# A change to a kernel

A Trainium2 kernel in raw Bass. Each change is traced through the code before it is run; then its result is given, and at the end why.

## The inputs

From the reference program:

~~~python
kernel_name = 'mk_xattn_ffn_d1_seqx_r4_6f6e0c'
~~~

The reference program's inputs, by name, type and shape:

~~~text
x: float32 [8, 512, 512]
ctx_512: float32 [8, 1601, 128]
L0_xattn_Wq: float32 [512, 512]
L0_xattn_Wkv_expand: float32 [1024, 128]
L0_xattn_Wout: float32 [512, 512]
L0_ffn_router_w: float32 [4096, 512]
L0_ffn_router_b: float32 [4096]
L0_ffn_expert_w: float32 [8, 512, 512]
L0_ffn_expert_b: float32 [8, 512]
~~~

## The kernel

This version passes the check below. Parts that the changes do not touch are left out, as marked.

~~~python
from contextlib import ExitStack
import concourse.bass as bass
from concourse import mybir
ALU = mybir.AluOpType
ACT = mybir.ActivationFunctionType
F32 = mybir.dt.float32
F32R = mybir.dt.float32r
BF16 = mybir.dt.bfloat16
AX_X = mybir.AxisListType.X
P = 128
B, S, H = 8, 512, 512
NH, HD = 16, 32
KC = H // P
QB = S // P
HC = P // HD
NE, O = 8, 512
ND = NE - 1
NT = B * S // P
NB = B * KC
UNITS = QB * 2
LEAD = 3
AHEAD = 3
STACK = 3 * HD
SHIFT_ROWS = 2
STACK_DMAS = 3 * HC // 2
# ... lines 26 to 28 left out
def build(nc, x, ctxT, wqT, wkvT, woT, routerT, router_b, expertT, expert_b, out):
    ctx = ExitStack()
    with ctx:
# ... lines 32 to 48 left out
        ident = keep("ident", [P, P], F32)
# ... lines 50 to 62 left out
        att = Place(keep.at)
# ... lines 64 to 68 left out
        xnT_h = att("xnT_h", [P, KC, S], F32R)
        xnT_l = att("xnT_l", [P, KC, S], F32R)
        ctx_raw = att("ctx_raw", [P, S], F32)
        ctx_h = att("ctx_h", [P, S], F32R)
        ctx_l = att("ctx_l", [P, S], F32R)
        early = (att.at - keep.at) // (4 * KC * O)
        v_sb = att("v_sb", [P, QB, H], F32)
        qk = att("qk", [P, 4, S], F32R)
        QH, QL, KH, KL = range(4)
        qk_st = [att(f"qk_st{i}", [P, 2, HC, S], F32R) for i in range(KC)]
        pT_at = att.at
        pT = [att(f"pT{kb}", [P, HC, S - kb * P], F32) for kb in range(QB)]
        pT_end = att.at
        ones = att("ones", [P, HD], F32)
        free_at = att.at
        nmax = att("nmax", [P, 2, HC * QB], F32)
        nm_h = att("nm_h", [P, P], F32R)
        nm_l = att("nm_l", [P, P], F32R)
# ... lines 87 to 92 stand in the diff
        oT_h = att("oT_h", [P, KC, S], F32R)
        oT_l = att("oT_l", [P, KC, S], F32R)
        wo_h = att("wo_h", [P, KC, H], F32R)
        wo_l = att("wo_l", [P, KC, H], F32R)
# ... lines 97 to 102 stand in the diff
        bias_row = att("bias_row", [P, O], F32, at=rows_at + 8 * O)
        bias_base = att("bias_base", [P, O], F32, at=rows_at + 12 * O)
        neg_expert = att("neg_expert", [P, O], F32, at=xr_at)
        raw = Place(pT_at)
        wq_raw = raw("wq_raw", [P, KC, H], F32)
        wkv_raw = raw("wkv_raw", [P, 2 * H], F32)
        wo_raw = raw("wo_raw", [P, KC, H], F32)
# ... lines 110 to 118 left out
        EARLY = 3
        hole_l = raw_at + slot * ND
        hole_h = raw_at + slot * (NE + ND)
# ... lines 122 to 125 left out
        rows_l = ffn("rows_l", [P, ND - EARLY, 2, O], F32, at=raw_at + slot * (NE + 5) - 4 * O)
        base_l = ffn("base_l", [P, KC, O], F32, at=free_at)
        logits_at = ffn.at
        logits = [ffn(f"logits{i}", [P, ND, O], F32) for i in range(2)]
# ... lines 130 to 136 left out
        second = ffn("second", [P, O], F32)
# ... lines 138 to 151 left out
        lg_all = nc.dram_tensor("lg_all", [NT * P, ND * O], F32, kind="Internal").ap()
        w_fix = nc.dram_tensor("w_fix", [NE, H, O], F32, kind="Internal").ap()
        rows_neg = nc.dram_tensor("rows_neg", [NE, KC * O], F32, kind="Internal").ap()
        rows_less = nc.dram_tensor("rows_less", [ND, O], F32, kind="Internal").ap()
        rows_bias = nc.dram_tensor("rows_bias", [ND, O], F32, kind="Internal").ap()
        hT_all = nc.dram_tensor("hT_all", [NT * P, 2 * H], F32, kind="Internal").ap()
        pairs = [ctx.enter_context(nc.psum_tensor(f"pair{i}", [P, 2, 512], F32)) for i in range(2)]
        ps = [ctx.enter_context(nc.psum_tensor(f"ps{i}", [P, 512], F32)) for i in range(4, 8)]
        s_ps = pairs[0]
        e_ps = pairs[1]
        j_ps = ps[2:4]
        o_ps = ps[0]
        d_ps = ps[1]
        r_ps = d_ps[0:HC * QB, 0:P]
        last_o_ps, last_d_ps = j_ps
        first_x_ps = (j_ps[0], j_ps[1], o_ps, d_ps)
        def first_banks(v):
            if v >= 4:
                return (o_ps if v < 6 else d_ps)[:].rearrange("p (j w) -> p j w", j=2)
            return e_ps if v >= 2 else s_ps
        first_k_ps, first_q_ps = e_ps[:, 0, :], e_ps[:, 1, :]
        l_ps = [pairs[i // 2][:, i % 2, :] for i in range(4)]
        h_ps = ps[0]
        taken_ps = [ps[1][:], ps[2][:]]
        names = """
            const_z const_one const_mask const_r wk_in wv_in wq0_in wq_in wo_in wk_hi wq0_hi wq1_hi wq_hi wv_hi wo_hi wk_lo wq0_lo wq1_lo wq_lo wv_lo wo_lo x0_in x1_in x2_in x_in ctx_in ln_st ln_var ln_rs ln_nm ln_nb xn_ok xT_mm xT_hi xT_lo ctx_split q_mm q_hi q_lo
            k_mm k_hi k_lo first0 first1 second0 second1 stacked0 stacked1 st_ones v_mm v_ok scores negmax turned nm_hi nm_lo rows_in shifted exps causal added pv summed
            logs recips refined o_ok o_hi o_lo wo_mm x1_ok xr_in0 xr_in1 xs_in0 xs_in1 x1_out0 x1_out1
            fw_hi fw_lo prep_in prep_ok prep_out base_in late_in fw_fix fixed fix_erows one_ok xb_in0 xb_in1 ln2_st ln2_var ln2_rs ln2_nm ln2_nb hn_ok
            hT_mm hT_hi hT_lo lg_mm lg_ok lg_first0 lg_first1 lg_first2 lg_out_a lg_out_b lg_out_c lg_out_d lg_in0 lg_in1 top gap_ok th_ok second_ok u_ok w2_ok count first_step c_sum c_half c_ok
            ew_hi ew_lo hT_out0 hT_out1 xe_in0 xe_in1 hT_in0 hT_in1
            y_mm acc y_out
        """.split()
        names += [f"raw{e}_in" for e in range(NE)]
        names += [f"fix{k}_in" for k in range(ND)]
        s = {n: sem(n) for n in names}
        def some(value):
            return not isinstance(value, int) or value > 0
# ... lines 190 to 196 left out
        PER_EXPERT = 3
        FIRST = 3
        FIRST_ORDER = [(0, 0), (0, 1), (1, 0), (1, 1), (0, 2), (1, 2)]
        FIRST_ORDER += [(k, i) for k in range(2, ND) for i in range(FIRST)]
        FIRST_POST = 4
        ROUTED = (NT - 1 - FIRST_POST) * PER_ROUTE
# ... lines 203 to 211 left out
        def expert_pieces(t):
            if t == 0:
                return []
            first = ROUTED + (t - 1) * PER_EXPERT
            return [divmod(w, PIECES) for w in range(first, min(first + PER_EXPERT, FINISHING))]
        def last_sum(i):
            return xr[:, i, :] if i < 2 else o_sb[i - 1][:]
        def f32(ap):
            return ap.bitcast(F32)
# ... lines 221 to 224 left out
        def target(c, v):
            k = v + LEAD
            return 1 + k // UNITS, k % UNITS
# ... lines 228 to 246 left out
        WARMING = (16, 2, 3, 3)
# ... lines 248 to 270 left out
        def out_block(c, v, last):
            for i, (c0, v0) in enumerate(OUT_FIRST_LAST if last else OUT_FIRST):
                chunk = (c - c0) * UNITS + v - v0
# ... lines 274 to 276 left out
        def summed_block(c, v, last):
            step = c * UNITS + v - (0 if last else 1)
            at = out_block(step // UNITS, step % UNITS, last)
# ... lines 280 to 282 left out
        def over_batches(eng, body, epilogue):
            body(0, True, True, True)
            with eng.Fori(1, B - 2) as b:
                body(b, False, True, True)
            body(B - 2, False, True, False)
            body(B - 1, False, False, False)
            epilogue()
        PREPARED = 16 * (2 + KC)
        RAW_BASE = routerT[:, 0, :].rearrange("(c p) o -> p c o", p=P)
        def raw_router(k):
            return routerT[:, k + 1, :].rearrange("(c p) o -> p c o", p=P)
# ... lines 294 to 300 stand in the diff
        FIRST_STEPS = (0, 2, 4, 6, 1, 3, 5, 7)
        STACK_SECOND = ((0, 0), (1, 1), (0, 2), (1, 0), (0, 1), (1, 2), (2, 0), (3, 1), (2, 2), (3, 0), (2, 1), (3, 2))
        def stack_part(queue, n, c, hh, g):
            done = f"{FIRST_STACKS[n] if isinstance(n, int) and n < 2 else 'stacked'}{hh // 2}"
            q, k = ((QH, KH), (QL, KH), (QH, KL))[g]
            queue.dma_start(f32(qk_st[c][g * HD:(g + 1) * HD, :, hh]),
                            f32(heads_of(n)[hh * HD:(hh + 1) * HD, q:k + 1:k - q])).then_inc(s[done], 16)
        def wait_stacked(eng, n, pair):
            if isinstance(n, int) and n < 2:
                eng.wait_ge(s[f"{FIRST_STACKS[n]}{pair}"], 16 * STACK_DMAS)
            else:
                eng.wait_ge(s[f"stacked{pair}"], (n - 1) * (16 * STACK_DMAS))
        FIRST_X = ("x0_in", "x1_in", "x2_in", "x_in")
        KEYS, VALUES = slice(0, H), slice(H, 2 * H)
        CHUNK0, CHUNK1, CHUNKS = slice(0, P), slice(P, 2 * P), slice(2 * P, H)
        WQ_ROWS = wqT.rearrange("(c p) n -> p c n", p=P)
        block = ctx.enter_context(nc.Block())
        @block.sync
        def _(sp):
            for i in range(QB):
                sp.dma_start(xt[:, i, :], x[i * P:(i + 1) * P, :]).then_inc(s[FIRST_X[i]], 16)
            sp.dma_start(ctx_raw[:], ctxT[0:P, :]).then_inc(s["ctx_in"], 16)
            sp.dma_start(wq_raw[:, :, CHUNK0], WQ_ROWS[:, :, CHUNK0]).then_inc(s["wq0_in"], 16)
            sp.dma_start(wq_raw[:, :, P:H], WQ_ROWS[:, :, P:H]).then_inc(s["wq_in"], 16)
            sp.dma_start(wo_raw[:], woT.rearrange("(c p) n -> p c n", p=P)).then_inc(s["wo_in"], 16)
            def rows(n, c):
                sp.wait_ge(s["nm_hi"], n + 1)
                sp.wait_ge(s["nm_lo"], n + 1)
                for k, part in enumerate((nm_h, nm_l)):
                    row = slice(STACK + k, STACK + k + 1)
                    sp.dma_start(f32(qk_st[c][row, 0].rearrange("p h (i q) -> p (h i) q", q=P)),
                                 f32(part[0:HC * QB, :])).then_inc(s["rows_in"], 16)
            def stack(n, c, parts=tuple((hh, g) for hh in range(HC) for g in range(3))):
                sp.wait_ge(s["k_hi"], n + 1)
                sp.wait_ge(s["k_lo"], n + 1)
                sp.wait_ge(s["q_hi"], n + 1)
                sp.wait_ge(s["q_lo"], n + 1)
                for hh, g in parts:
                    stack_part(sp, n, c, hh, g)
            def tokens(ap, b):
                return ap[b * S:(b + 1) * S, :].rearrange("(i p) h -> p i h", p=P)
# ... lines 342 to 344 left out
            def block(ap, b, i):
                return ap[b * S + i * P:b * S + (i + 1) * P, :]
# ... lines 347 to 354 left out
            def body(b, first, more, further):
                for c in range(KC):
# ... lines 357 to 364 left out
                    if not first:
# ... lines 366 to 383 left out
                    if first and c == 1:
                        sp.wait_ge(s["prep_ok"], 3)
                        sp.dma_start(rows_less, neg_row[0:ND, :]).then_inc(s["prep_out"], 16)
                        for a in range(KC):
                            cols = slice(a * O, (a + 1) * O)
                            sp.dma_start(rows_neg[:, cols], neg_expert[0:NE, :]).then_inc(s["prep_out"], 16)
                        sp.dma_start(rows_bias, bias_row[0:ND, :]).then_inc(s["prep_out"], 16)
            def load_corrections(c):
                sp.wait_ge(s["shifted"], (NB - KC + c) * UNITS)
                rows, base, ks, done = ((rows_e, base_e, slice(0, EARLY), s["base_in"]) if c == 2 else
                                        (rows_l, base_l, slice(EARLY, ND), s["late_in"]))
                if c == 2:
                    sp.dma_start(base[:], RAW_BASE).then_inc(done, 16)
                sp.dma_start(rows[:, :, 1, :], spread(rows_less[ks, :])).then_inc(done, 16)
                sp.dma_start(rows[0:1, :, 0, :], rows_bias[ks, :].rearrange("k o -> () k o")).then_inc(done, 16)
                if c == 3:
                    sp.wait_ge(s["summed"], NB - 1)
                    sp.dma_start(base[:], RAW_BASE).then_inc(done, 16)
            def load_block(t, i):
                sp.dma_start(xb[i][:], x1[bass.ds(t * P, P), :]).then_inc(s[f"xb_in{i}"], 16)
            def epilogue():
                sp.wait_ge(s["shifted"], NB * UNITS)
# ... lines 406 to 412 left out
                sp.wait_ge(s["pv"], (NB - 1) * QB + 1)
                sp.dma_start(w_raw[:, ND - 1], raw_router(ND - 1)).then_inc(s[f"fix{ND - 1}_in"], 16)
# ... lines 415 to 442 left out
            def store_logits(t, part, k, tile, a, b):
                sp.wait_ge(s["lg_ok"], t * ND + k)
# ... lines 445 to 486 left out
            for e in range(ND):
                sp.wait_ge(s["lg_mm"], t * ND + e + 1)
# ... lines 489 to 513 left out
        def _(pe):
# ... lines 515 to 532 left out
            def keys(c, b, bank):
# ... lines 534 to 536 left out
                three(pe, bank[:], wkv_h[:, cols], wkv_l[:, cols], ctx_h[:], ctx_l[:], True, True)\
                    .then_inc(s["k_mm"], 1)
            def values(kb, bank=j_ps[0]):
                rows = slice(kb * P, (kb + 1) * P)
                three(pe, bank[:], ctx_h[:, rows], ctx_l[:, rows], wkv_h[:, H:2 * H], wkv_l[:, H:2 * H],
                      True, True)\
                    .then_inc(s["v_mm"], 1)
# ... lines 544 to 549 left out
            def scores(n, c, v, heads=(0, 1), mask=False):
                u = n * UNITS + v
                i, pair = block_of(v), v % 2
                w = (i + 1) * P
                if v < 2 and 0 in heads:
                    wait_stacked(pe, n, pair)
                dst = first_pass_of(v)
                narrow = v >= UNITS - 2
                for j in heads:
                    hh = 2 * pair + j
                    if narrow:
                        pe.wait_ge(s["negmax"], 2 * u - 1 if pair == 0 else 2 * u - 2)
                    elif v == 0:
                        pe.wait_ge(s["negmax"], 2 * u - 2 + 2 * j)
                    else:
                        pe.wait_ge(s["negmax"], 2 * u - 1 + j)
                    mm = pe.matmul(dst[:, j, 0:w], qk_st[c][0:STACK, 0, hh, i * P:w], qk_st[c][0:STACK, 1, hh, 0:w],
                                   start=(j == 0 or not narrow), stop=not mask, skip_group_check=narrow)
                    if not mask:
                        mm.then_inc(s["scores"], 1)
                if narrow:
                    pe.matmul(dst, ident_r[:], mask_r[:].rearrange("p q -> p () q").broadcast_to([P, 2, P]), start=False,
                              stop=True, skip_group_check=True).then_inc(s["scores"], 2)
                elif mask:
                    for j in heads:
                        pe.matmul(dst[:, j, i * P:w], ident_r[:], mask_r[:], start=False, stop=True)\
                            .then_inc(s["scores"], 1)
            def turn_maxima(n, c):
                pe.wait_ge(s["negmax"], (n + 1) * UNITS * 2)
                if some(n - 1):
                    pe.wait_ge(s["refined"], 2 * (n - 1))
                pe.transpose(r_ps, nmax[:, c % 2, :], ident[:]).then_inc(s["turned"], 1)
            def shifted_scores(n, c, v, final=False):
# ... lines 583 to 585 left out
                kb, pair = v // 2, v % 2
                w = S - kb * P
                if v == 0:
                    pe.wait_ge(s["rows_in"], (n + 1) * (16 * SHIFT_ROWS))
                if final and v:
                    if v >= 2:
                        pe.wait_ge(s["exps"], u - 1)
                elif v > UNITS // 2:
                    pe.wait_ge(s["exps"], u - 1)
                elif some(u):
                    pe.wait_ge(s["exps"], u)
                for j in range(2):
                    hh = 2 * pair + j
# ... lines 599 to 604 left out
                mm.then_inc(s["shifted"], 1)
            def values_of(n, c, b, kb):
                pe.wait_ge(s["causal"], n * UNITS + 2 * kb + 2)
                pe.wait_ge(s["v_ok"], b * QB + kb + 1)
# ... lines 609 to 616 left out
                if kb > 0:
                    mm.then_inc(s["pv"], 1)
            def first_sums(n, turned):
                if turned:
                    pe.wait_ge(s["nm_hi"], n + 2)
                    pe.wait_ge(s["nm_lo"], n + 2)
                for hh in range(HC):
                    mm = pe.matmul(d_ps[hh * HD:(hh + 1) * HD, 0:P], ones[:], pT[0][:, hh, 0:P],
                                   start=True, stop=True, tile_position=(0, hh * HD), skip_group_check=True)
                mm.then_inc(s["pv"], 1)
            def other_sums(n):
                pe.wait_ge(s["added"], (n + 1) * ADDS)
                for hh in range(HC):
                    mm = pe.matmul(d_ps[hh * HD:(hh + 1) * HD, P:S], ones[:], acc[:, hh, :],
                                   start=True, stop=True, tile_position=(0, hh * HD), skip_group_check=True)
                mm.then_inc(s["summed"], 1)
            def last_group(kb):
                n, c, b = NB - 1, KC - 1, B - 1
                pe.wait_ge(s["exps"], n * UNITS + 2 * kb + 2)
# ... lines 636 to 638 left out
                for hh in range(HC):
                    h = c * HC + hh
                    pe.matmul(last_o_ps[hh * HD:(hh + 1) * HD, kb * P:S], v_sb[:, kb, h * HD:(h + 1) * HD],
                              pT[kb][:, hh, :], start=(kb == 0), stop=(kb == QB - 1),
                              tile_position=(0, hh * HD), skip_group_check=True)
                for hh in range(HC):
                    mm = pe.matmul(last_d_ps[hh * HD:(hh + 1) * HD, kb * P:S], ones[:], pT[kb][:, hh, :],
                                   start=(kb == 0), stop=(kb == QB - 1), tile_position=(0, hh * HD),
                                   skip_group_check=True)
                mm.then_inc(s["summed" if kb == QB - 1 else "pv"], 1)
# ... lines 649 to 652 left out
            def first_scores(v):
                i, pair = block_of(v), v % 2
# ... lines 655 to 657 left out
                if v == pair:
                    wait_stacked(pe, 0, pair)
                if pair:
                    pe.wait_ge(s["negmax"], v + 1)
                elif v >= 4:
                    pe.wait_ge(s["v_ok"], v // 2 + 1)
                for j in range(2):
                    hh = 2 * pair + j
                    pe.matmul(dst[:, j, 0:w], qk_st[0][0:STACK, 0, hh, i * P:w], qk_st[0][0:STACK, 1, hh, 0:w],
                              start=(j == 0 or not narrow), stop=False, skip_group_check=True)
                if narrow:
                    pe.matmul(dst[:, :, i * P:w], ident_r[:], mask_r[:].rearrange("p q -> p () q").broadcast_to([P, 2, P]),
                              start=False, stop=True, skip_group_check=True).then_inc(s["scores"], 2)
                else:
# ... lines 672 to 681 stand in the diff
                pe.wait_ge(s["xT_hi"], 2 * half + 2)
                pe.wait_ge(s["xT_lo"], 2 * half + 2)
                part = slice(half * 2 * P, (half + 1) * 2 * P)
                for k in range(KC):
                    pe.matmul(first_q_ps[:, part], wq_h[:, k, CHUNK0], xnT_h[:, k, part], start=(half + k == 0), stop=False,
                              skip_group_check=True)
                    pe.matmul(first_q_ps[:, part], wq_h[:, k, CHUNK0], xnT_l[:, k, part], start=False, stop=False,
# ... lines 689 to 693 left out
            for k in range(KC):
                mm = pe.matmul(first_q_ps, wq_l[:, k, CHUNK0], xnT_h[:, k, :], start=False, stop=(k == KC - 1),
                               skip_group_check=True)
            mm.then_inc(s["q_mm"], 1)
            keys(1, 0, j_ps[0])
# ... lines 699 to 703 left out
            keys(2, 0, j_ps[0])
            pe.wait_ge(s["wv_hi"], 1)
            pe.wait_ge(s["wv_lo"], 1)
            values(0, o_ps)
# ... lines 708 to 713 left out
            freed("K", 0)
            freed("Q", 0)
            pe.wait_ge(s["const_r"], 2)
            for v in FIRST_STEPS[0:2]:
                first_scores(v)
            for kb, bank in ((2, o_ps), (3, d_ps)):
                pe.wait_ge(s["v_ok"], kb - 1)
# ... lines 721 to 729 stand in the diff
                held = [("K", b * KC + AHEAD - 1), ("Q", b * KC + AHEAD - 1)]
                def take(bank, task, k):
                    freed(*held[bank])
                    held[bank] = (task, k)
                for c in range(KC):
                    n = b * KC + c
                    ahead = more or c == 0
# ... lines 737 to 744 left out
                    def turn_tokens(i):
                        take(1 - i % 2, "LNT", (b + 1) * QB + i)
                        norm_turn((b + 1) * QB + i, i, j_ps[1 - i % 2])
                    if first and c == 1:
                        pe.wait_ge(s["wo_hi"], 2)
                        pe.wait_ge(s["wo_lo"], 1)
                    for v in range(UNITS):
                        out = not first and out_block(c, v, last) is not None
# ... lines 753 to 755 left out
                        if not masked((c if v else c - 1) % KC, (v - 1) % UNITS, last) and (more or c + g < KC):
                            scores(n + g, (c + g) % KC, vv, (1,))
                        if c == 0 and v in VALUE and not first:
# ... lines 759 to 764 left out
                        if v == SUMMED and not (first and c == 0):
# ... lines 766 to 768 left out
                        if v == key_step(c) and ahead:
                            take(key_bank(c), "K", n + AHEAD)
                            keys((c + AHEAD) % KC, b if c == 0 else b + 1, j_ps[key_bank(c)])
                        if c == 0 and more:
                            for i in TURNED.get(v, ()):
# ... lines 774 to 788 left out
            def epilogue():
                last_group(QB - 1)
                pe.wait_ge(s["exps"], NB * UNITS)
# ... lines 792 to 841 left out
            def route(t, i, more):
                pe.wait_ge(s["hT_hi"], t + 1)
                pe.wait_ge(s["hT_lo"], t + 1)
                for k in range(ND):
                    if k != 3 and some(t * ND + (k - 3 if k > 3 else k - 2)):
                        pe.wait_ge(s["lg_ok"], t * ND + (k - 3 if k > 3 else k - 2))
                    bank = l_ps[k % 4]
# ... lines 849 to 856 left out
            with pe.Fori(2, NT // 2 - 1) as pair:
                t = pair * 2
# ... lines 859 to 862 left out
            def experts(t, i, pair, loading):
                pe.wait_ge(s[f"hT_in{i}"], (pair + 1) * 16)
                for e in range(NE):
                    if loading:
                        pe.wait_ge(s["ew_hi"], e + 1)
                        pe.wait_ge(s["ew_lo"], e + 1)
                        if e < 3:
                            pe.wait_ge(s["lg_ok"], NT * ND - 2 + e)
# ... lines 871 to 878 left out
            with pe.Fori(1, NT // 2 - 1) as pair:
                for i in range(2):
                    experts(pair * 2 + i, i, pair, False)
# ... lines 882 to 884 left out
        def _(act):
            def load_router(k):
                if k == 0:
                    act.wait_ge(s["q_mm"], NB)
                    act.wait_ge(s["k_mm"], NB)
                    act.wait_ge(s["v_mm"], B * QB)
                act.dma_start(w_raw[:, k], raw_router(k)).then_inc(s[f"fix{k}_in"], 16)
            def hi_router(k):
                if k == 0:
                    for pair in range(2):
                        wait_stacked(act, NB - 1, pair)
                act.wait_ge(s["fw_fix"], (k + 1) * FIXES)
                act.activation(w_h[:, k], w_raw[:, k], ACT.Copy).then_inc(s["fw_hi"], 1)
            def hi_weight(dst, src, loaded, done):
                act.wait_ge(s[loaded], 16)
                act.activation(dst, src, ACT.Copy).then_inc(s[done], 1)
            def turned_tokens(g, i, bank):
                act.wait_ge(s["xT_mm"], g + 1)
                act.activation(xnT_h[:, :, i * P:(i + 1) * P], bank[:].rearrange("p (k q) -> p k q", k=KC), ACT.Copy)\
# ... lines 904 to 911 stand in the diff
                    .then_inc(s[name + "_hi"], 1)
            def hi_shift(n):
                act.wait_ge(s["turned"], n + 1)
                if some(n * (16 * SHIFT_ROWS)):
                    act.wait_ge(s["rows_in"], n * (16 * SHIFT_ROWS))
                act.activation(nm_h[0:HC * QB, :], r_ps, ACT.Copy).then_inc(s["nm_hi"], 1)
# ... lines 918 to 922 left out
            def inverse(n, c, totals=d_ps):
                act.wait_ge(s["summed"], n + 1)
# ... lines 925 to 932 left out
            def norm_tokens(g, i):
                act.wait_ge(s["ln_nb"], g + 1 - QB)
                act.activation(xt[:, i, :], xt[:, i, :], ACT.Identity, scale=rstd[:, i:i + 1], bias=nmean[:, i:i + 1])\
                    .then_inc(s["xn_ok"], 1)
            act.preload_act_table_set("natural_log_exp_and_others")
            def shift_ones(k):
                act.activation(qk_st[k][STACK:STACK + SHIFT_ROWS, 1].rearrange("p h s -> p (h s)"),
                               ones[STACK:STACK + SHIFT_ROWS, 0:1].broadcast_to([SHIFT_ROWS, HC * S]), ACT.Copy)\
                    .then_inc(s["st_ones"], 1)
            act.wait_ge(s["const_z"], 8)
            shift_ones(1)
# ... lines 944 to 950 stand in the diff
                act.wait_ge(s["q_hi"], n + 1)
                act.wait_ge(s["q_lo"], n + 1)
                for hh, g in parts:
                    stack_part(act, n, n, hh, g)
            def first_values(kb, bank):
                act.wait_ge(s["v_mm"], kb + 1)
                act.activation(v_sb[:, kb, :], bank[:], ACT.Copy).then_inc(s["v_ok"], 1)
            turned_tokens(0, 0, first_x_ps[0])
            act.wait_ge(s["ctx_in"], 16)
            act.activation(ctx_h[:], ctx_raw[:], ACT.Copy).then_inc(s["ctx_split"], 1)
            hi_weight(wkv_h[:, KEYS], wkv_raw[:, KEYS], "wk_in", "wk_hi")
            turned_tokens(1, 1, first_x_ps[1])
            hi_weight(wq_h[:, :, CHUNK0], wq_raw[:, :, CHUNK0], "wq0_in", "wq0_hi")
            for i in range(2, QB):
# ... lines 965 to 994 stand in the diff
                act.wait_ge(s[name], 1)
            def body(b, first, more, further):
                last = not more
                for c in range(KC):
                    n = b * KC + c
                    ahead = more or c == 0
                    for v in range(UNITS):
                        u = n * UNITS + v
                        kb, pair = v // 2, 2 * (v % 2)
                        if first and c == 0 and v == 2:
                            act.wait_ge(s["wo_lo"], 1)
                        src = (s_ps if v % 2 else e_ps) if last and c == KC - 1 else second_pass_of(v)
                        act.wait_ge(s["shifted"], u + 1)
                        if some(n):
                            act.wait_ge(s["pv"], (n - 1) * QB + kb + 1)
                            act.wait_ge(s["added"], (n - 1) * ADDS + max(v - 1, v % 2 + 1))
                        act.activation(pT[kb][:, pair:pair + 2, :], src[:, :, 0:S - kb * P], ACT.Exp, bias=zero[:])\
                            .then_inc(s["exps"], 1)
                        if c == 0 and v in VALUE and not first:
                            kv = VALUE[v]
                            act.wait_ge(s["v_mm"], b * QB + kv + 1)
                            if some(b):
                                act.wait_ge(s["pv"], (b * KC - 1) * QB + kv + 1)
                            act.activation(v_sb[:, kv, :], j_ps[0][:], ACT.Copy).then_inc(s["v_ok"], 1)
                        if QUERY.get(v) == KC - 1 and ahead:
                            hi_of(n + AHEAD, QH, "q", j_ps[1])
                        if c == 0 and more:
                            for i in TURNED.get(v, ()):
                                turned_tokens((b + 1) * QB + i, i, j_ps[1 - i % 2])
                        if v == key_step(c) and ahead:
                            hi_of(n + AHEAD, KH, "k", j_ps[key_bank(c)])
# ... lines 1026 to 1028 left out
                        if (c, v) in split and not (first and c == 0):
                            d = split[c, v]
                            if first:
                                act.wait_ge(s["prep_out"], PREPARED)
                            hi_outputs(n - c + d, d % KC, b if d >= 0 else b - 1)
                        if v == INVERTED and not (first and c == 0):
# ... lines 1035 to 1037 left out
                        if (c, v) in NORMALISED and further:
                            i = NORMALISED.index((c, v))
                            norm_tokens((b + 2) * QB + i, i)
# ... lines 1041 to 1048 left out
            def hi_block(t, i):
                act.wait_ge(s["hT_mm"], t + 1)
                if t >= FIRST:
                    act.wait_ge(s["lg_mm"], FIRST_ORDER.index((ND - 1, 1)) + 1 if t == FIRST else (t - 1) * ND)
# ... lines 1053 to 1055 left out
            def firsts(t, group):
# ... lines 1057 to 1061 left out
                for j, e in enumerate(es):
# ... lines 1063 to 1065 left out
                    act.wait_ge(s["u_ok"], t * ND + e)
# ... lines 1067 to 1075 left out
            def load_logits(t):
# ... lines 1077 to 1089 left out
                act.dma_start(logits[t % 2][:], logits_of(t, 0, ND)).then_inc(s[f"lg_in{t % 2}"], 16)
# ... lines 1091 to 1110 left out
            def copy_logits(t, k):
                act.wait_ge(s["lg_mm"], t * ND + k + 1)
# ... lines 1113 to 1132 left out
                if t == NT - 1 and k == 2:
                    act.wait_ge(s["lg_ok"], t * ND + 3)
# ... lines 1135 to 1214 left out
        def _(dve):
# ... lines 1216 to 1227 left out
            def block_statistics(b, i):
                if b == 0:
                    dve.wait_ge(s[FIRST_X[i]], 16)
                elif i == 0:
                    dve.wait_ge(s["x_in"], (b + 1) * 16)
                statistics(b * QB + i, i, xt[:, i, :], "ln")
                mean_variance(b * QB + i, i, "ln")
# ... lines 1235 to 1241 left out
            def lo_of(n, part, name, bank):
                dve.wait_ge(s[name + "_hi"], n + 1)
                full, heads = bank, heads_of(n)
                hi = f32(heads[:, part - 1])
                if name == "q":
                    dve.scalar_tensor_tensor(heads[:, part], full[:], SCALE, hi, ALU.mult, ALU.subtract)\
                        .then_inc(s["q_lo"], 1)
                else:
                    dve.tensor_tensor(heads[:, part], full[:], hi, ALU.subtract).then_inc(s["k_lo"], 1)
            def maxima(n, c, v, mask=False):
                u = n * UNITS + v
                i, pair = block_of(v), v % 2
                if v == 0 and some(n - 1):
                    dve.wait_ge(s["turned"], n - 1)
                if mask:
                    at = 2 * pair * QB + i
                    dve.wait_ge(s["scores"], 2 * u + 2)
                    dve.tensor_reduce(nmax[:, c % 2, at:at + QB + 1:QB], first_pass_of(v)[:, :, 0:(i + 1) * P], AX_X, ALU.max,
                                      negate=True).then_inc(s["negmax"], 2)
                for j in range(0 if mask else 2):
                    at = (2 * pair + j) * QB + i
                    dve.wait_ge(s["scores"], 2 * u + 1 + j)
                    row = s_ps[:, j, 0:(i + 1) * P]
                    dve.tensor_tensor_reduce(row, row, future[:, S - (i + 1) * P:S], -1.0, -MASKED, ALU.add, ALU.min,
                                             accum_out=nmax[:, c % 2, at:at + 1]).then_inc(s["negmax"], 1)
            def lo_shift(n):
                dve.wait_ge(s["nm_hi"], n + 1)
                if some(n * (16 * SHIFT_ROWS)):
                    dve.wait_ge(s["rows_in"], n * (16 * SHIFT_ROWS))
                rows = slice(0, HC * QB)
                dve.tensor_tensor(nm_l[rows, :], r_ps, f32(nm_h[rows, :]), ALU.subtract).then_inc(s["nm_lo"], 1)
# ... lines 1273 to 1278 left out
            def scaled(n, c, totals=o_ps):
# ... lines 1280 to 1282 left out
            def residual(b, i, bank):
                dve.wait_ge(s[f"xr_in{i % 2}"], (b * (QB // 2) + i // 2 + 1) * 16)
                dve.wait_ge(s["wo_mm"], b * QB + i + 1)
                dve.tensor_tensor(xr[:, i % 2, :], j_ps[bank][:], xr[:, i % 2, :], ALU.add).then_inc(s["x1_ok"], 1)
# ... lines 1287 to 1293 left out
            dve.memset(f32(qk_st[0][STACK:STACK + SHIFT_ROWS, 1]), 1.0).then_inc(s["st_ones"], 1)
            block_statistics(0, 0)
            block_statistics(0, 1)
            for i in range(2):
                norm_block(i)
                block_statistics(0, i + 2)
            norm_block(2)
            turned_tokens(0, 0, first_x_ps[0])
            norm_block(3)
            for i in range(1, QB):
                turned_tokens(i, i, first_x_ps[i])
# ... lines 1305 to 1315 stand in the diff
                dve.wait_ge(s["scores"], 2 * k + 2)
                dve.tensor_reduce(nmax[:, 0, at:at + QB + 1:QB], first_banks(v)[:, :, 0:(i + 1) * P], AX_X,
# ... lines 1318 to 1326 stand in the diff
            def body(b, first, more, further):
                last = not more
                for c in range(KC):
                    n = b * KC + c
                    ahead = more or c == 0
                    for v in range(UNITS):
                        if v == TURN + 1 and (more or c < KC - 1):
                            lo_shift(n + 1)
                        if not (first and c == 0):
# ... lines 1336 to 1339 left out
                        i = None if first else summed_block(c, v, last)
                        if i is not None:
                            residual(b - 1, i, out_bank(i, last))
                        if (c, v) == key_rest(c) and ahead:
                            lo_of(n + AHEAD, KL, "k", j_ps[key_bank(c)])
                        if c == 0 and more:
                            for i in TURNED.get(v, ()):
                                turned_tokens((b + 1) * QB + i, i, j_ps[1 - i % 2])
                        if (c, v) in STATISTICS and further:
                            block_statistics(b + 2, STATISTICS.index((c, v)))
# ... lines 1350 to 1352 left out
                        if QUERY.get(v) == KC - 1 and ahead:
                            lo_of(n + AHEAD, QL, "q", j_ps[1])
                        if last:
                            for k, q in FIX_EARLY.get((c, v), ()):
# ... lines 1357 to 1377 left out
            def fix_router(k, q):
                half = slice(q % 2 * (KC // 2), (q % 2 + 1) * (KC // 2))
                w = w_raw[:, k, half]
                if q == 0:
                    dve.wait_ge(s[f"fix{k}_in"], 16)
                    if k == 0:
                        dve.wait_ge(s["base_in"], 3 * 16)
                        dve.wait_ge(s["added"], (NB - 1) * ADDS)
# ... lines 1386 to 1430 left out
            def best_two(t, piece):
# ... lines 1432 to 1446 left out
                else:
# ... lines 1448 to 1452 left out
                    if t:
                        dve.wait_ge(s["u_ok"], t * ND)
                    dve.wait_ge(s["top"], at + 5)
                    dve.tensor_tensor(second[:], tree[:, 4], tree[:, 9], ALU.max).then_inc(s["second_ok"], 1)
                    dve.wait_ge(s["second_ok"], t + 1)
                    dve.tensor_tensor(gap, tree[:, 8], second[:], ALU.subtract).then_inc(s["gap_ok"], 1)
# ... lines 1459 to 1483 left out
            def weigh(t, e):
                i = t % 2
                at = t * COUNTS
                if e < NE - 1:
                    dve.wait_ge(s["count"], at + e + 1)
                    if e:
                        dve.wait_ge(s["u_ok"], t * ND + e)
# ... lines 1491 to 1555 left out
        def _(pool):
            pool.memset(ident[:], 0.0).then_inc(s["const_z"], 1)
# ... lines 1558 to 1565 left out
            pool.affine_select(out=ident[:], in_=ident[:], compare_op=ALU.not_equal, fill=1.0, base=0,
                               pattern=[[-1, P]], channel_multiplier=1).then_inc(s["const_one"], 1)
            diagonal = future[:, S - P:S]
# ... lines 1569 to 1572 left out
            pool.tensor_tensor(ident_r[:], ident[:], zero[:].broadcast_to([P, P]), ALU.add).then_inc(s["const_r"], 1)
            pool.tensor_tensor(mask_r[:], diagonal, zero[:].broadcast_to([P, P]), ALU.add).then_inc(s["const_r"], 1)
# ... lines 1575 to 1577 left out
            def split_context(b):
                pool.wait_ge(s["ctx_in"], (b + 1) * 16)
                if some(b * KC):
                    pool.wait_ge(s["k_mm"], b * KC)
                    pool.wait_ge(s["v_mm"], b * QB)
                pool.tensor_tensor(ctx_h[:], ctx_raw[:], zero[:].broadcast_to([P, S]), ALU.add).then_inc(s["ctx_split"], 1)
# ... lines 1584 to 1605 left out
            def lo_weight(made, dst, src, hi, done):
                pool.wait_ge(s[made], 1)
                pool.tensor_tensor(dst, src, f32(hi), ALU.subtract).then_inc(s[done], 1)
            for i in range(QB):
                deviation(i, i, "ln")
            pool.wait_ge(s["xn_ok"], QB)
            lo_context(0)
            lo_weight("wk_hi", wkv_l[:, KEYS], wkv_raw[:, KEYS], wkv_h[:, KEYS], "wk_lo")
            for cols, made, done in ((CHUNK0, "wq0_hi", "wq0_lo"), (CHUNK1, "wq1_hi", "wq1_lo"), (CHUNKS, "wq_hi", "wq_lo")):
                lo_weight(made, wq_l[:, :, cols], wq_raw[:, :, cols], wq_h[:, :, cols], done)
            lo_weight("wv_hi", wkv_l[:, VALUES], wkv_raw[:, VALUES], wkv_h[:, VALUES], "wv_lo")
# ... lines 1617 to 1624 stand in the diff
                offset(g, i, "ln", nmean)
            def add(n, v):
                kb, pair = v // 2, 2 * (v % 2)
                at = n * ADDS + v - 2
                heads = slice(pair, pair + 2)
# ... lines 1630 to 1635 stand in the diff
                    pool.wait_ge(s["added"], at - 1)
                    cols = slice((kb - 1) * P, S - P)
                    pool.tensor_tensor(acc[:, heads, cols], acc[:, heads, cols], pT[kb][:, heads, :], ALU.add)\
                        .then_inc(s["added"], 1)
            def hide_future(u, kb, v):
                pool.wait_ge(s["exps"], u + 1)
                pair = 2 * (v % 2)
                diag = pT[kb][:, pair:pair + 2, 0:P]
                pool.affine_select(out=diag, in_=diag, compare_op=ALU.is_ge, fill=0.0, base=0,
                                   pattern=[[0, 2], [1, P]], channel_multiplier=-1).then_inc(s["causal"], 1)
            for i in range(QB):
                scales(1, i)
            pool.wait_ge(s["wo_hi"], 2)
            pool.tensor_tensor(wo_l[:], wo_raw[:], f32(wo_h[:]), ALU.subtract).then_inc(s["wo_lo"], 1)
            pool.wait_ge(s["wo_lo"], 1)
            pool.wait_ge(s["prep_in"], 5 * 16)
            router_rows = slice(0, ND)
            pool.tensor_tensor(neg_row[router_rows, :], neg_row[router_rows, :], own_row[router_rows, :], ALU.subtract)\
                .then_inc(s["prep_ok"], 1)
            pool.tensor_tensor(bias_row[router_rows, :], bias_row[router_rows, :], bias_base[router_rows, :],
# ... lines 1656 to 1662 left out
            def add_row(at, k):
                pool.wait_ge(s["prep_out"], PREPARED)
                pool.wait_ge(s["fixed"], at * 16)
                pool.dma_start(whole(w_fix[k]), rows_neg[k:k + 1, :].broadcast_to([P, KC * O]), accum_op=ALU.add,
                               max_dma_last_dim=8192).then_inc(s["fixed"], 16)
            def fix_expert(at):
                e = at // 2
                if at % 2 == 0:
                    copy_weight(at, e, expertT[:, e, :])
                else:
                    add_row(at, e)
            def body(b, first, more, further):
                for c in range(KC):
                    n = b * KC + c
                    for v in range(UNITS):
                        if n < NB - 1:
                            hide_future(n * UNITS + v, v // 2, v)
                        if v >= 2 and n < NB - 1:
                            pool.wait_ge(s["causal"], n * UNITS + v + 1)
# ... lines 1682 to 1706 left out
            done = 0
# ... lines 1708 to 1746 left out
~~~

## The check

Each version is built for the chip and then run in the instruction-level simulator with its race detector on. The run must end, and the outputs must be finite and agree with the reference within bounds. A version can fail by a data race, a semaphore race, a deadlock, NaN or inf, wrong values, a read of memory that it has not written, or a refusal by the build. The simulator fills memory that was never written with NaN and refuses most reads of bytes that still belong to an earlier tile.

## Change 1, to the kernel above

~~~diff
--- before.py
+++ after.py
@@ -87,6 +87,7 @@
         future = att("future", [P, S], F32)
         ident_r = att("ident_r", [P, P], F32R, at=c_all_at)
         mask_r = att("mask_r", [P, P], F32R, at=c_all_at + 4 * P)
+        acc_at = att.at
         acc = att("acc", [P, HC, S - P], F32)
         o_sb = [att(f"o_sb{i}", [P, S], F32) for i in range(3)]
         prep_at = att.at
@@ -97,6 +98,7 @@
         xr_at = att.at
         xr = att("xr", [P, 2, H], F32)
         qk_second = att("qk_second", [P, 4, S], F32R, at=prep_at + 4 * KC * S)
+        qk_third = att("qk_third", [P, 4, S], F32R, at=acc_at)
         rows_at = prep_at
         own_row = att("own_row", [P, O], F32, at=rows_at)
         neg_row = att("neg_row", [P, O], F32, at=rows_at + 4 * O)
@@ -294,7 +296,7 @@
         def spread(rows):
             return rows.rearrange("k o -> () k o").broadcast_to([P, rows.shape[0], O])
         def heads_of(n):
-            return qk_second if isinstance(n, int) and n == 1 else qk
+            return {1: qk_second, 2: qk_third}.get(n, qk) if isinstance(n, int) else qk
         FIRST_STACKS = ("first", "second")
         STACK_SP = ((0, 1), (0, 2), (0, 0), (2, 1), (2, 2), (2, 0))
         STACK_ACT = ((1, 2), (1, 0), (1, 1), (3, 2), (3, 0), (3, 1))
@@ -672,10 +674,12 @@
                     for j in range(2):
                         pe.matmul(dst[:, j, i * P:w], ident_r[:], mask_r[:], start=False, stop=True,
                                   skip_group_check=True).then_inc(s["scores"], 1)
+            def warm(times, bank):
+                for _ in range(times):
+                    pe.transpose(bank, ident[:], ident[:])
             pe.wait_ge(s["const_one"], 1)
             for i in range(QB):
-                for _ in range(WARMING[i]):
-                    pe.transpose(s_ps[:, 0, 0:P], ident[:], ident[:])
+                warm(WARMING[i], s_ps[:, 0, 0:P])
                 norm_turn(i, i, first_x_ps[i])
             pe.wait_ge(s["wq0_hi"], 1)
             for half in range(2):
@@ -721,9 +725,13 @@
                 values(kb, bank)
             for v in FIRST_STEPS[2:]:
                 first_scores(v)
+            pe.wait_ge(s["negmax"], 2 * UNITS - 2)
+            warm(4, o_ps[:, 0:P])
             turn_maxima(0, 0)
             for v in range(LEAD):
                 scores(1, 1, v, (0, 1) if v < LEAD - 1 else (0,))
+                if v < LEAD - 1:
+                    warm((6, 3)[v], o_ps[:, 0:P])
             pe.wait_ge(s["st_ones"], KC)
             def body(b, first, more, further):
                 last = not more
@@ -904,8 +912,8 @@
                     .then_inc(s["xT_hi"], 1)
             def hi_of(n, part, name, bank):
                 act.wait_ge(s[name + "_mm"], n + 1)
-                if not isinstance(n, int) or n >= 2:
-                    stacked = 0 if isinstance(n, int) and n == 2 else n - 1
+                if not isinstance(n, int) or n >= 3:
+                    stacked = 0 if isinstance(n, int) and n == 3 else n - 1
                     wait_stacked(act, stacked, 0)
                     wait_stacked(act, stacked, 1)
                 act.activation(heads_of(n)[:, part], bank[:], ACT.Copy, scale=SCALE if name == "q" else 1.0)\
@@ -944,7 +952,11 @@
             act.wait_ge(s["x0_in"], 16)
             act.dma_start(wkv_raw[:, KEYS], wkvT[:, KEYS]).then_inc(s["wk_in"], 16)
             act.dma_start(wkv_raw[:, VALUES], wkvT[:, VALUES]).then_inc(s["wv_in"], 16)
-            shift_ones(2)
+            act.dma_start(own_row[0:ND, :], routerT[0, 1:NE, :]).then_inc(s["prep_in"], 16)
+            act.dma_start(neg_row[0:ND, :], routerT[0, 0:1, :].broadcast_to([ND, O])).then_inc(s["prep_in"], 16)
+            act.dma_start(bias_row[0:ND, :], router_b[1:NE, :]).then_inc(s["prep_in"], 16)
+            act.dma_start(bias_base[0:ND, :], router_b[0:1, :].broadcast_to([ND, O])).then_inc(s["prep_in"], 16)
+            act.dma_start(neg_expert[0:NE, :], expertT[0, :, :]).then_inc(s["prep_in"], 16)
             def stack(n, parts):
                 act.wait_ge(s["k_hi"], n + 1)
                 act.wait_ge(s["k_lo"], n + 1)
@@ -965,30 +977,25 @@
                 turned_tokens(i, i, first_x_ps[i])
             hi_weight(wq_h[:, :, CHUNK1], wq_raw[:, :, CHUNK1], "wq_in", "wq1_hi")
             hi_weight(wq_h[:, :, CHUNKS], wq_raw[:, :, CHUNKS], "wq_in", "wq_hi")
-            hi_weight(wo_h[:, 0:KC // 2], wo_raw[:, 0:KC // 2], "wo_in", "wo_hi")
             hi_of(0, KH, "k", first_k_ps)
+            hi_of(0, QH, "q", first_q_ps)
             hi_weight(wkv_h[:, VALUES], wkv_raw[:, VALUES], "wv_in", "wv_hi")
-            hi_of(0, QH, "q", first_q_ps)
             hi_of(1, KH, "k", j_ps[0])
             stack(0, STACK_ACT[:3])
             hi_of(1, QH, "q", j_ps[1])
+            hi_of(2, KH, "k", j_ps[0])
             stack(0, STACK_ACT[3:])
-            hi_weight(wo_h[:, KC // 2:], wo_raw[:, KC // 2:], "wo_in", "wo_hi")
             first_values(0, o_ps)
             first_values(1, d_ps)
+            hi_of(2, QH, "q", j_ps[1])
+            hi_weight(wo_h[:, 0:KC // 2], wo_raw[:, 0:KC // 2], "wo_in", "wo_hi")
             first_values(2, o_ps)
             first_values(3, d_ps)
-            act.dma_start(own_row[0:ND, :], routerT[0, 1:NE, :]).then_inc(s["prep_in"], 16)
-            act.dma_start(neg_row[0:ND, :], routerT[0, 0:1, :].broadcast_to([ND, O])).then_inc(s["prep_in"], 16)
-            act.dma_start(bias_row[0:ND, :], router_b[1:NE, :]).then_inc(s["prep_in"], 16)
-            act.dma_start(bias_base[0:ND, :], router_b[0:1, :].broadcast_to([ND, O])).then_inc(s["prep_in"], 16)
-            act.dma_start(neg_expert[0:NE, :], expertT[0, :, :]).then_inc(s["prep_in"], 16)
-            hi_of(2, QH, "q", j_ps[1])
-            hi_of(2, KH, "k", j_ps[0])
-            norm_tokens(QB, 0)
+            hi_weight(wo_h[:, KC // 2:], wo_raw[:, KC // 2:], "wo_in", "wo_hi")
+            for i in range(QB - 1):
+                norm_tokens(QB + i, i)
             hi_shift(0)
-            for i in range(1, QB):
-                norm_tokens(QB + i, i)
+            norm_tokens(QB + QB - 1, QB - 1)
             act.wait_ge(s["prep_in"], 5 * 16)
             act.activation(neg_expert[0:NE, :], neg_expert[0:NE, :], ACT.Copy, scale=-1.0).then_inc(s["prep_ok"], 1)
             for name in ("wk_lo", "wq0_lo", "wq1_lo", "wq_lo", "wv_lo"):
@@ -1305,11 +1312,11 @@
             lo_of(0, KL, "k", first_k_ps)
             lo_of(0, QL, "q", first_q_ps)
             lo_of(1, KL, "k", j_ps[0])
-            for i in range(2):
+            for i in range(QB - 1):
                 block_statistics(1, i)
             lo_of(1, QL, "q", j_ps[1])
-            for i in range(2, QB):
-                block_statistics(1, i)
+            lo_of(2, KL, "k", j_ps[0])
+            block_statistics(1, QB - 1)
             def first_maxima(k, v):
                 i, pair = block_of(v), v % 2
                 at = 2 * pair * QB + i
@@ -1318,9 +1325,9 @@
                                   ALU.max, negate=True).then_inc(s["negmax"], 2)
             for k, v in enumerate(FIRST_STEPS):
                 first_maxima(k, v)
-            lo_of(2, QL, "q", j_ps[1])
+                if k == 1:
+                    lo_of(2, QL, "q", j_ps[1])
             lo_shift(0)
-            lo_of(2, KL, "k", j_ps[0])
             dve.wait_ge(s["const_mask"], 1)
             for v in range(LEAD):
                 maxima(1, 1, v)
@@ -1617,8 +1624,10 @@
             pool.wait_ge(s["const_r"], 2)
             for name in ("wk_lo", "wq0_lo", "wq1_lo", "wq_lo", "wv_lo"):
                 pool.wait_ge(s[name], 1)
-            pool.memset(f32(qk_st[KC - 1][STACK:STACK + SHIFT_ROWS, 1]), 1.0).then_inc(s["st_ones"], 1)
-            pool.wait_ge(s["st_ones"], KC)
+            pool.memset(f32(qk_st[2][STACK:STACK + SHIFT_ROWS, 1]), 1.0).then_inc(s["st_ones"], 1)
+            pool.wait_ge(s["st_ones"], 3)
+            pool.memset(f32(qk_st[3][STACK:STACK + SHIFT_ROWS, 1]), 1.0).then_inc(s["st_ones"], 1)
+            pool.wait_ge(s["st_ones"], 4)
             def scales(b, i):
                 g = b * QB + i
                 deviation(g, i, "ln")
@@ -1630,6 +1639,9 @@
                 if kb == 1:
                     if some(n):
                         pool.wait_ge(s["summed"], n)
+                    else:
+                        wait_stacked(pool, 2, pair // 2)
+                        wait_stacked(pool, 2, 1 - pair // 2)
                     pool.tensor_tensor(acc[:, heads, :], pT[0][:, heads, P:S], pT[1][:, heads, :], ALU.add)\
                         .then_inc(s["added"], 1)
                 else:
~~~

### Trace

1. Hunks in order.
- `acc_at` names the byte offset of `acc`. `qk_third` [P,4,S] F32R is placed there, and `heads_of(2)` now returns it.
- PE gains `warm`. The prologue warming keeps its bank. New transposes go to `o_ps[:, 0:P]` behind `negmax` ≥ 14, with 6 and 3 more between the `scores(1,1,v)` calls.
- `hi_of` waits from n = 3 on, and n = 3 waits on stack 0.
- ACT drops `shift_ones(2)`, moves the five `prep_in` loads early, and reorders `hi_of`, `hi_weight`, `norm_tokens` and `hi_shift(0)`.
- DVE moves `block_statistics(1,2)`, `lo_of(2,KL)` and `lo_of(2,QL)` earlier.
- Pool memsets the ones rows of `qk_st[2]` and `qk_st[3]`, with `st_ones` waits 3 and 4.
- Pool `add` for n = 0, kb = 1 waits for both `stacked` semaphores.

2. Bytes of `qk_third`. Its size is 4*512*4 = 8192 per partition. `acc` is 4*384*4 = 6144, and each `o_sb` is 2048. So QH, QL and KH (parts 0 to 2) lie on `acc`, and KL lies exactly on `o_sb[0]`. It ends before `o_sb[1]` and before `prep_at`. The alias adds no space. The raw weights start at `pT_at` and take 8192+4096+8192 = 20480, which equals the four pT tiles (4*1280*4), so they do not reach `acc`.

3. Does something overwrite `qk_third` before its stack DMAs have read it? The first `acc` write is `add(0,2)` on Pool. There `some(0)` is false, so the else branch runs with pair = 0: `wait_stacked(pool, 2, 0)` and `wait_stacked(pool, 2, 1)`, each (2-1)*16*6 = 96. `add(0,3)` has pair = 2 and waits for the same two in the other order. All twelve reads of stack 2 have landed first. Full DMA counts are what the Trainium skill's DMA page asks for.

4. Can `o_sb[0]` be written sooner? The printed `inverse(n)` starts with `summed` ≥ n+1. `other_sums(0)` gives that increment after `added` ≥ ADDS, hence after Pool's waits. `residual` targets `xr`. The bodies of `inverse` and `scaled` are left out, but the `summed` gate is in print.

5. Writers and readers of `qk_third`: `hi_of(2)` writes parts QH and KH, `lo_of(2)` writes QL and KL through the same `heads_of`, and `stack_part` reads through `heads_of(n)`. The n here is an int. The symbolic loop starts at b = 1 and falls to `qk`. All names agree.

6. Reuse of `qk`. Its users are n = 0, then n = 3, 4 and on. `hi_of(3)` waits `wait_stacked(act, 0, 0/1)`, both first-semaphores at 96, so stack 0 has landed. `hi_of(4)` waits stack 3 at 192. `lo_of(3)` waits `k_hi`/`q_hi` ≥ 4 and inherits the order. No data race on `qk`.

7. A removed order: `hi_of(3)` used to wait for stack 2. Could stack 3 now raise `stacked0` while stack 2 is in flight, so that a wait at 96 is met by a mixture? Stack 3 needs all four of k_hi, k_lo, q_hi and q_lo ≥ 4. These come in c = 0 at `key_step(0)` and at the last QUERY step. PE runs a group and three steps ahead, so step v = 5 issues `scores(2,0)` behind `stacked0` and v = 6 issues `scores(2,1)` behind `stacked1`. Also, ACT at n = 1, v = 0 waits `added` ≥ 1, which comes after Pool's two waits. If the fourth q_mm or its split falls at the end of c = 0, stack 3 is ordered. The values of QUERY and `key_step`, and SP's body lines that call `stack`, are left out. No printed line shows a failure; this stays the open risk.

8. Does Pool's new wait close a cycle? Stack 2 needs the prologue `hi_of(2)` and `lo_of(2)`, both ahead of the bodies, and SP's issue. ACT and DVE prologues do not need `add(0,2)`. PE already needed stack 2 at v = 5. Of SP's waits before stack 2, none in print needs `added`.

9. ACT order against PE. `hi_of(2,KH)` needs `keys(2,0,j_ps[0])`, which precedes `values(0)`. The bank needs k_lo ≥ 2, and DVE gives it in `lo_of(1,KL)` before the statistics. `hi_weight` of VALUES now follows `hi_of(0,QH)`; that needs only q_mm ≥ 1, earlier on PE than the `wv_hi` wait. `first_values(0)` and `(1)` come before `hi_of(2,QH)`. `queries` for n = 2 must sit in left-out lines before `freed("K", 0)`, since the code from there to the body is nearly all printed and has no query. No stall of ACT holds PE back there.

10. DVE order. After k = 1, `lo_of(2,QL)` waits q_hi ≥ 3. PE's `first_scores(1)` waits negmax ≥ 2, `first_scores(3)` ≥ 4, and `first_scores(4)` waits v_ok ≥ 3. ACT reaches q_hi = 3 and then `first_values(2)` without DVE maxima; Q bank release needs only `lo_of(1,QL)`. `block_statistics(1,2)` needs the same x_in ≥ 32 as index 0 did before that subtraction. No cycle.

11. `norm_tokens(QB..QB+2)` before `hi_shift(0)` waits `ln_nb` from Pool's `scales(1,i)`. Those follow the lo weights and the memsets. Pool's `wo_hi` ≥ 2 wait is after `scales`, and ACT issues both wo halves before these norms. `scales(1,3)` needs `block_statistics(1,3)`, which precedes the maxima.

12. `st_ones`: DVE gives one, ACT's `shift_ones(1)` one, and Pool one, so 3 needs all three. Pool's fourth comes only after that wait. PE's wait for KC = 4 stands before the bodies. All four tiles get their rows, and the first scores read only rows 0 to 95.

13. Warm transposes. `negmax` ≥ 14 is seven maxima in the order 0,2,4,6,1,3,5. `o_ps` holds v = 4 and 5, both read by then. v = 7 is in `d_ps`, another bank. Values in `o_ps` were read before v_ok ≥ 3. ACT and DVE do not touch `o_ps` until the n = 0 sums. fp32 input, identity and output match the older warming. The transposes leave junk and set bits, but `o_ps` already held score junk before `values_of`, so its start flag must already cope; those lines are left out.

14. Early prep loads. `own_row` to `bias_base` cover 8192 bytes from `prep_at`, the place of `oT_h`; `qk_second` starts at +8192. `neg_expert` lies on `xr`.

15. wo timing. pT[1] overlaps `wo_raw`, and ACT waits `wo_lo` at v = 2; pT[0] overlaps only `wq_raw`, whose lo waits remain.

16. Weighing. The riskiest new access is Pool's first `acc` write over `qk_third`, closed by the paired `wait_stacked(pool, 2, ...)`. What remains is the stack 2 to stack 3 order of step 7, a possible semaphore race that the printed lead of `scores` makes unlikely. The forecast is a pass.

Verdict before the run: it passes the check (chance of passing: 77 in 100).

### Result

The version failed with a semaphore race.

~~~text
SemaphoreRace: SP (I-216) increments semaphore 147:stacked1 from 96 to 112 and is not ordered after Pool (I-14854)'s wait for it >= 96, which can be met by SP (I-194) (incremented it to 16), SP (I-195) (incremented it to 32), SP (I-196) (incremented it to 48), SP (I-197) (incremented it to 64), SP (I-198) (incremented it to 80), SP (I-199) (incremented it to 96) and also by SP (I-195) (incremented it to 32), SP (I-196) (incremented it to 48), SP (I-197) (incremented it to 64), SP (I-198) (incremented it to 80), SP (I-199) (incremented it to 96) and this update: on hardware the wait may pass after either.
~~~

## Trying a fix

Step 7 names this fault: stack 3's DMA (I-216) may raise `stacked1` to 112, unordered after stack 2's (I-194 to I-199) and Pool's I-14854 wait at 96. The changed `hi_of` condition drops that order; SP must wait for stack 2 itself, on both pairs.

~~~diff
--- before.py
+++ after.py
@@ -334,4 +334,7 @@
                                  f32(part[0:HC * QB, :])).then_inc(s["rows_in"], 16)
             def stack(n, c, parts=tuple((hh, g) for hh in range(HC) for g in range(3))):
+                if isinstance(n, int) and n == 3:
+                    for pair in range(2):
+                        wait_stacked(sp, 2, pair)
                 sp.wait_ge(s["k_hi"], n + 1)
                 sp.wait_ge(s["k_lo"], n + 1)
~~~

SP's waits count all six increments of 16 on each semaphore, so stack 3's increments follow those that Pool's waits counted. Stack 2 was issued earlier on the same queue, so SP waits only for DMAs in flight and closes no cycle. ACT keeps its wait on stack 0, and no space is added. Later stacks follow through `hi_of`'s n - 1 wait. Left-out calls of `stack` and a hidden second fault remain the risk. Chance of passing: 85 in 100.

The patched version passed the check.

The run confirms that SP's own waits order stack 3 after stack 2; the patched version was not run on a chip. The patch cures the fault and keeps the early `hi_of(3, ...)`. It gives up an overlap: SP holds stack 3, and all it issues afterwards, until stack 2 has landed. The calls of `stack` are left out, so that the new guard meets stack 3 rests on a call that passes the plain integer 3, which the passing run bears out.

## Why change 1 failed

Of the DMA increments of 16 on one semaphore, one that a wait did not count must be ordered after that wait or after the increments it counted. Before the change, `hi_of(3, ...)` waited for stack 2, and `stack(3)` waits `k_hi` and `q_hi` ≥ 4. The change lets `hi_of(3, ...)` wait for stack 0 alone, so stack 3's increment of `stacked1` is ordered neither after Pool's new wait at 96 nor after all six increments of stack 2 that this wait counts.

On a chip, such a mixture would let Pool write `acc` over `qk_third` while a DMA still reads it. The DMA page warns that in-flight DMAs sharing a semaphore fill each other's count, so harm is possible; not run, and the distance in time may make it rare.

The trace in hindsight. Step 7 raised the right question but left it as an open risk, called unlikely in step 16. It cited that "ACT at n = 1, v = 0 waits `added` ≥ 1", but `hi_of(n + AHEAD, ...)` for stack 3 is called in the body of n = 0, c = 0, where `if some(n)` is false. That wait comes after the increments of `q_hi` and `k_hi` that release stack 3, so it orders nothing there. Nor did the step show that the fourth `q_mm` or `k_mm` follows PE's waits; nothing printed establishes that. "No printed line shows a failure" inverted the burden: the diff removes the printed order between the two stacks and adds a wait on their shared semaphores.

Step 3 concluded "All twelve reads of stack 2 have landed first" from the value 96 alone. A full count proves that only if no other DMA can contribute to it, and stack 3 uses the same names. Step 16 then named this very wait as the one that closes the riskiest access. The arithmetic of 96 and 192 was right.

To carry over. When a change loosens a wait that kept successive groups of increments apart, or adds a wait on a semaphore that they share, list the shared semaphores and prove, for every wait on the earlier group's count, old or new, that each of the later group's increments is ordered after that wait or after all the increments it counts.
